# A change to a kernel

A Trainium2 kernel in raw Bass. Each change is traced through the code before it is run; then its result is given, and at the end why.

## The inputs

The reference program's inputs, by name, type and shape:

~~~text
x: float32 [12500, 64]
src: int32 [212500]
dst: int32 [212500]
edge_attr_32: float32 [212500, 32]
edge_type_200: int32 [212500]
L0_gnn_r: float32 [200, 64]
L0_gnn_W: float32 [64, 64]
L1_gnn_W1: float32 [64, 160]
L1_gnn_b1: float32 [64]
L1_gnn_W2: float32 [64, 64]
L1_gnn_b2: float32 [64]
L1_gnn_w_ih: float32 [192, 64]
L1_gnn_w_hh: float32 [192, 64]
L1_gnn_b_ih: float32 [192]
L1_gnn_b_hh: float32 [192]
L2_gnn_W1: float32 [64, 128]
L2_gnn_b1: float32 [128]
L2_gnn_W2: float32 [128, 64]
L2_gnn_b2: float32 [64]
L2_gnn_eps: float32 [1]
L3_gnn_W_l: float32 [64, 64]
L3_gnn_b_l: float32 [64]
L3_gnn_W_r: float32 [64, 64]
~~~

## The kernel

This version passes the check below. Parts that the changes do not touch are left out, as marked.

~~~python
from contextlib import ExitStack
import concourse.bass as bass
from concourse import mybir
ALU = mybir.AluOpType
ACT = mybir.ActivationFunctionType
AX_X = mybir.AxisListType.X
F32 = mybir.dt.float32
BF16 = mybir.dt.bfloat16
I32 = mybir.dt.int32
P = 128
N_NODES = 12500
N_EDGES = 212500
F = 64
EDGE_F = 32
HID = 128
J = 104
NP = J * P
JG = 4
GN = JG * P
GROUPS = J // JG
CHUNKS = 4
JC = J // CHUNKS
# ... lines 23 to 30 left out
PARTS = 2
PACK = P
BASE_MAX = NP - P
EPS = 1e-5
RING = 4
# ... lines 36 to 39 left out
def need(eng, sem, value):
    if not (isinstance(value, int) and value <= 0):
        eng.wait_ge(sem, value)
def first_then_loop(eng, n):
    yield 0
    with eng.Fori(1, n) as i:
        yield i
def gnn_kernel(nc, x_in, src_steps, src_cols, dst_cols, edge_t, w0bd, w1ab, w1c, w2b, wgate, bih, bhh,
               w21, b21, w22, b22, eps_in, wl3, wr3b, out):
    with ExitStack() as ctx:
        def sb(c, name, shape, dt=F32):
            return c.enter_context(nc.sbuf_tensor(name, shape, dt))
        def psum(c, name, shape, dt=F32):
            return c.enter_context(nc.psum_tensor(name, shape, dt))
        def lasting_sem(name):
            return ctx.enter_context(nc.semaphore(name))
        stage_sems = []
        def sem(name):
            stage_sems.append(nc.alloc_semaphore(name=name))
            return stage_sems[-1]
# ... lines 60 to 64 left out
        a_tab = nc.dram_tensor("a_tab", [NP, F], F32).ap()
        b_tab = nc.dram_tensor("b_tab", [NP, F], F32).ap()
        h2_tab = nc.dram_tensor("h2_tab", [NP, F], F32).ap()
        h3_tab = nc.dram_tensor("h3_tab", [NP, F], F32).ap()
        parts = [nc.dram_tensor(f"part{k}", [NP + P, F], F32).ap() for k in range(PARTS)]
        cnt_tab = nc.dram_tensor("cnt_tab", [J, P], F32).ap()
        def by_node(tab):
            return tab[0:NP, :].rearrange("(j p) f -> p j f", p=P)
        x_nm = sb(ctx, "x_nm", [P, J, F])
        h_nm = sb(ctx, "h_nm", [P, J, F])
        acc_t = sb(ctx, "acc_t", [P, NP])
# ... lines 76 to 80 left out
        dinv = sb(ctx, "dinv", [P, J])
        rcnt = sb(ctx, "rcnt", [P, J])
# ... lines 83 to 86 left out
        ident = sb(ctx, "ident", [P, P])
# ... lines 88 to 93 left out
        w0_sb = sb(ctx, "w0_sb", [P, P])
        w1ab_sb = sb(ctx, "w1ab_sb", [P, 2 * P])
# ... lines 96 to 98 left out
        bg_sb = sb(ctx, "bg_sb", [P, 4 * F])
        w21_sb = sb(ctx, "w21_sb", [F, HID])
        b21_sb = sb(ctx, "b21_sb", [HID, 1])
        w22_sb = sb(ctx, "w22_sb", [HID, F])
        b22_sb = sb(ctx, "b22_sb", [P, F])
        eps1 = sb(ctx, "eps1", [P, 1])
        wl3_sb = sb(ctx, "wl3_sb", [F, F])
        wr3_sb = sb(ctx, "wr3_sb", [F + 1, F])
        passed = lasting_sem("passed")
        def hold(eng, semaphore, value):
            if not (isinstance(value, int) and value <= 0):
                eng.wait_ge(semaphore, value)
                eng.sem_inc(passed, 1)
        slot_done = [[lasting_sem(f"slot_done{b}_{k}") for k in range(K)] for b in range(2)]
# ... lines 113 to 168 stand in the diff
        with ExitStack() as ph:
            norm = Norm(ph, 0, dinv)
            cols_i = sb(ph, "cols_i", [P, 2, TILES], I32)
            hi_b = sb(ph, "hi_b", [P, TILES], BF16)
            one_lo = sb(ph, "one_lo", [P, 2, P, K], BF16)
            one_hi = sb(ph, "one_hi", [P, 2, J, K], BF16)
            iota_k = sb(ph, "iota_k", [P, P, K], BF16)
            iota_i = sb(ph, "iota_i", [P, P], I32)
            pidx_i = sb(ph, "pidx_i", [P, 1], I32)
            zero_b = sb(ph, "zero_b", [P, J], BF16)
            bias_i = sb(ph, "bias_i", [P, 3 * F])
            range_p = sb(ph, "range_p", [P, 2, SUPERS])
            range_c = sb(ph, "range_c", [HALF, 2, 4])
            more_i = sb(ph, "more_i", [HALF, 2, 2], I32)
            rows = sb(ph, "rows", [1, 5, SUPERS])
            deg = sb(ph, "deg", [P, 3, J])
            ps_deg = psum(ph, "ps_deg", [P, 512])
            ps_t = psum(ph, "ps_t", [P, 4, P])
            ps_b = psum(ph, "ps_b", [P, 3, 2 * P])
            ids_in, x_loaded, w_loaded, biases_in = sem("ids_in"), sem("x_loaded"), sem("w_loaded"), sem("biases_in")
            iotas, zeros_ready, zeroed, idents = sem("iotas"), sem("zeros_ready"), sem("zeroed"), sem("idents")
            prep = sem("prep")
            ranges_ready, ranges_turned, range_cols, ranges_spread = (
                sem("ranges_ready"), sem("ranges_turned"), sem("range_cols"), sem("ranges_spread"))
            los, his, counted = sem("los"), sem("his"), sem("counted")
            zero_ready, codes_ready, deg_ready, deg_rooted = (
                sem("zero_ready"), sem("codes_ready"), sem("deg_ready"), sem("deg_rooted"))
            with nc.Block() as block:
                @block.sync
                def _(sp):
                    sp.dma_start(cols_i[:, 0, :], src_cols).then_inc(ids_in, 16)
                    sp.dma_start(cols_i[:, 1, :], dst_cols).then_inc(ids_in, 16)
                    sp.dma_start(x_nm[:, :, :], by_node(x_in)).then_inc(x_loaded, 16)
                    sp.wait_ge(zeros_ready, 1)
                    for k in range(PARTS):
                        sp.dma_start(parts[k].rearrange("(p j) f -> p (j f)", p=P),
                                     acc_t[:, 0:(J + 1) * F]).then_inc(zeroed, 16)
                    norm.store(sp, u_tab, 0)
                    sp.wait_ge(zeroed, 16 * PARTS)
                @block.gpsimd
                def _(pool):
                    pool.iota(iota_i[:, :], [[1, P]], base=0, channel_multiplier=0).then_inc(iotas, 1)
                    pool.iota(pidx_i[:, :], [[1, 1]], base=0, channel_multiplier=1).then_inc(iotas, 1)
                    pool.memset(zero_b[:, :], 0.0).then_inc(zero_ready, 1)
                    pool.memset(zero_t[:, :], 0.0).then_inc(zero_ready, 1)
                    pool.memset(acc_t[:, 0:(J + 1) * F], 0.0).then_inc(zeros_ready, 1)
                @block.scalar
                def _(act):
                    loads = ((w0_sb, w0bd), (w1ab_sb, w1ab), (w1c_sb, w1c), (w2_sb, w2b), (wg_sb, wgate),
                             (w21_sb, w21), (b21_sb, b21), (w22_sb, w22), (wl3_sb, wl3), (wr3_sb, wr3b))
                    for tile, source in loads:
                        act.dma_start(tile[:, :], source).then_inc(w_loaded, 16)
                    act.dma_start(b22_sb[:, :], b22.to_broadcast([P, F])).then_inc(w_loaded, 16)
                    act.dma_start(bias_i[:, :], bih.to_broadcast([P, 3 * F])).then_inc(biases_in, 16)
                    act.dma_start(bg_sb[:, 0:2 * F], bhh[:, 0:2 * F].to_broadcast([P, 2 * F])).then_inc(biases_in, 16)
                    act.dma_start(bg_sb[:, 3 * F:4 * F], bhh[:, 2 * F:3 * F].to_broadcast([P, F])).then_inc(biases_in, 16)
                    act.dma_start(eps1[:, :], eps_in.to_broadcast([P, 1])).then_inc(biases_in, 16)
                    act.wait_ge(w_loaded, 16 * (len(loads) + 1))
                    act.wait_ge(deg_ready, 1)
                    nc.scalar.activation(deg[:, 2, :], deg[:, 0, :], ACT.Sqrt).then_inc(deg_rooted, 1)
                    norm.activation(act)
                @block.vector
                def _(dve):
                    n = 0
                    def step(ins):
                        nonlocal n
                        n += 1
                        ins.then_inc(prep, 1)
# ... lines 237 to 268 left out
                    dve.tensor_reduce(range_p[:, 0, :], by_step, AX_X, ALU.min).then_inc(ranges_ready, 1)
                    dve.tensor_reduce(range_p[:, 1, :], by_step, AX_X, ALU.max).then_inc(ranges_ready, 1)
# ... lines 271 to 363 left out
        def before(eng, s):
# ... lines 365 to 369 left out
        with ExitStack() as ph:
# ... lines 371 to 387 left out
            win_in = [sem(f"l0_win_in{b}") for b in range(2)]
            win_x, rel_f, rel_ready, dst_spread, src_spread = (
                sem(f"l0_{n}") for n in ("win_x", "rel_f", "rel_ready", "dst_spread", "src_spread"))
            hot_ready, same_ready, dup_ready, ndup_ready, small, at_ready = (
                sem(f"l0_{n}") for n in ("hot_ready", "same_ready", "dup_ready", "ndup_ready", "small", "at_ready"))
            earlier_set = sem("l0_earlier_set")
            relx_ready, dstx_spread, hotx_ready, msgx_done = (
                sem(f"l0_{n}") for n in ("relx_ready", "dstx_spread", "hotx_ready", "msgx_done"))
            msg_main, msg_done, msg_copied, tot_done, tot_copied = (
                sem(f"l0_{n}") for n in ("msg_main", "msg_done", "msg_copied", "tot_done", "tot_copied"))
            with nc.Block() as block:
                @block.sync
                def _(sp):
                    for i in first_then_loop(sp, HALF):
                        for b in range(2):
                            s = 2 * i + b
                            base, more = window_parts(i, b, sp)
                            hold(sp, msg_done, s - 1)
                            sp.dma_start(u_win[:, b, :], u_tab[bass.ds(base, P), :]).then_inc(win_in[b], 16)
                            with sp.If(more > 0):
                                seen = before(sp, s)
                                with sp.Fori(0, more) as w:
                                    hold(sp, msg_main, s + 1)
                                    hold(sp, msgx_done, seen + w + 1)
                                    sp.dma_start(u_win[:, b, :],
                                                 u_tab[bass.ds(further(sp, base, w), P), :]).then_inc(win_x, 16)
                                    hold(sp, win_x, (seen + w + 1) * 16)
                @block.vector
                def _(dve):
# ... lines 417 to 425 left out
                    for i in first_then_loop(dve, HALF):
                        for b in range(2):
# ... lines 428 to 442 left out
                            dve.tensor_tensor(dup[:, :, :], same[:, b, :, :],
                                              ps_earlier[:, 0:1, :].to_broadcast([P, K, P]), ALU.mult).then_inc(dup_ready, 1)
                            need(dve, small, s)
                            dve.wait_ge(dup_ready, s + 1)
                            dve.tensor_reduce(ndup[:, 0, :], dup[:, :, :], AX_X, ALU.add).then_inc(ndup_ready, 1)
                            need(dve, at_ready, s)
                            dve.wait_ge(ndup_ready, s + 1)
                            dve.scalar_tensor_tensor(out=ndup[:, 1, :], in0=ndup[:, 0, :], scalar=0.0,
                                                     in1=spare[:, tiles], op0=ALU.is_gt, op1=ALU.mult).then_inc(small, 1)
                            for k in range(K - PARTS, K):
                                need(dve, slot_done[b][k], 16 * i)
                            dve.wait_ge(small, s + 1)
                            dve.tensor_tensor(row_at[:, b, :], ndup[:, 1, :], srcf[:, tiles], ALU.add).then_inc(at_ready, 1)
# ... lines 456 to 473 left out
                def _(pe):
# ... lines 475 to 497 left out
                    for i in first_then_loop(pe, HALF):
                        for b in range(2):
                            s = 2 * i + b
                            word = pe.value_load(meta[0:1, bass.ds(s, 1)], min_val=0, max_val=BASE_MAX * PACK + PACK - 1)
                            more = word % PACK
                            if not (isinstance(s, int) and s == 0):
# ... lines 504 to 511 left out
                            with pe.If(more > 0):
                                seen = before(pe, s)
                                with pe.Fori(0, more) as w:
                                    hold(pe, relx_ready, seen + w + 1)
                                    for k in range(K):
                                        last = pe.matmul(ps_dst[:, k, :], relxb[:, k:k + 1].to_broadcast([P, P]),
# ... lines 518 to 530 left out
                def _(act):
                    def copy_total(b, s, i_of):
                        act.wait_ge(tot_done, s + 1)
                        for k in range(K - PARTS, K):
                            hold(act, slot_done[b][k], 16 * i_of)
                        nc.scalar.activation(total[:, b, :, :], ps_tot[:, :, :], ACT.Copy).then_inc(tot_copied, 1)
                    for i in first_then_loop(act, HALF):
                        for b in range(2):
                            s = 2 * i + b
                            if not (isinstance(s, int) and s == 0):
# ... lines 541 to 543 left out
                            nc.scalar.activation(msg[:, b, :, :], ps_msg[:, b, :, :], ACT.Copy).then_inc(msg_copied, 1)
                    copy_total(1, SUPERS - 1, HALF - 1)
                @block.gpsimd
                def _(pool):
                    for i in first_then_loop(pool, HALF):
                        for b in range(2):
                            s = 2 * i + b
                            hold(pool, at_ready, s + 1)
                            hold(pool, tot_copied, s + 1)
                            for k in range(K):
                                if k >= PARTS:
                                    hold(pool, slot_done[b][k - PARTS], 16 * i + 16)
                                else:
                                    hold(pool, slot_done[1 - b][k + K - PARTS], 16 * i + (16 if b else 0))
                                pool.indirect_dma_start(
                                    parts[k % PARTS][:, :], bass.IndirectOffsetOnAxis(ap=row_at[:, b, k:k + 1], axis=0),
                                    total[:, b, k, :], None, compute_op=ALU.add).then_inc(slot_done[b][k], 16)
                    for b in range(2):
                        for k in range(K):
# ... lines 563 to 706 stand in the diff
                    s = RING * i + r
                    hold(sp, landed[r], LANDED * i)
                    sp.dma_start(idx[:, r, :], src_steps[bass.ds(s, 1), :, :].rearrange("s p k -> p (s k)")
                                 ).then_inc(idx_in[r], 16)
        def gather_rows(pool, idx, idx_in, table, dest, landed, used):
            for i in first_then_loop(pool, TURNS):
                for r in range(RING):
                    s = RING * i + r
                    hold(pool, used, s - RING + 1)
                    hold(pool, idx_in[r], 16 * i + 16)
                    for k in range(K):
                        pool.indirect_dma_start(
                            dest[:, r, k, :], None, table[:, :],
                            bass.IndirectOffsetOnAxis(ap=idx[:, r, k:k + 1], axis=0)).then_inc(landed[r], 16)
        end_stage()
        with ExitStack() as ph:
# ... lines 723 to 734 left out
            ps_dst = psum(ph, "ps_dst1", [P, K, P])
            ps_pre = psum(ph, "ps_pre", [P, 2, K, F])
            ps_seg = psum(ph, "ps_seg1", [P, 2, 4, P])
            ps_iota = psum(ph, "ps_iota1", [P, 4, P])
            idx_in, win_in, edge_in, landed = ([sem(f"l1_{n}{r}") for r in range(RING)]
                                               for n in ("idx_in", "win_in", "edge_in", "landed"))
            iota_set, cleared, ones_ready, win_x, rel_f, rel_ready, dst_spread, hot_t_ready, hot_ready = (
                sem(f"l1_{n}") for n in ("iota_set", "cleared", "ones_ready", "win_x", "rel_f", "rel_ready", "dst_spread",
                                         "hot_t_ready", "hot_ready"))
            relx_ready, dstx_spread, hotx_ready, prex_done, segx_hot, segx_done = (
                sem(f"l1_{n}") for n in ("relx_ready", "dstx_spread", "hotx_ready", "prex_done", "segx_hot", "segx_done"))
            pre_main, pre_done, pre_added, act_ready, seg_main, acc_done = (
                sem(f"l1_{n}") for n in ("pre_main", "pre_done", "pre_added", "act_ready", "seg_main", "acc_done"))
            with nc.Block() as block:
                @block.sync
                def _(sp):
                    for i in first_then_loop(sp, TURNS):
                        for r in range(RING):
# ... lines 753 to 755 left out
                            sp.dma_start(idx[:, r, :], src_steps[bass.ds(s, 1), :, :].rearrange("s p k -> p (s k)")
                                         ).then_inc(idx_in[r], 16)
                            hold(sp, pre_done, s - RING + 1)
                            sp.dma_start(edge[:, r, :], edge_t[:, bass.ds(s * ST, ST)]).then_inc(edge_in[r], 16)
                            sp.dma_start(b_win[:, r, :], b_tab[bass.ds(base, P), :]).then_inc(win_in[r], 16)
                            with sp.If(more > 0):
                                seen = before(sp, s)
                                with sp.Fori(0, more) as w:
                                    hold(sp, pre_main, s + 1)
                                    hold(sp, prex_done, seen + w + 1)
                                    sp.dma_start(b_win[:, r, :],
                                                 b_tab[bass.ds(further(sp, base, w), P), :]).then_inc(win_x, 16)
                                    hold(sp, win_x, (seen + w + 1) * 16)
                @block.gpsimd
                def _(pool):
                    gather_rows(pool, idx, idx_in, a_tab, a_rows, landed, pre_added)
                @block.vector
                def _(dve):
                    def one_hots(b, offsets):
                        return dve.tensor_tensor(hot[:, b, :, :], ps_iota[:, 0:1, :].to_broadcast([P, K, P]),
                                                 offsets[:, :, None].to_broadcast([P, K, P]), ALU.is_equal)
                    dve.tensor_copy(ps_iota[:, 0, :], iotab[:, :]).then_inc(iota_set, 1)
                    dve.memset(acc_t[:, :], 0.0).then_inc(cleared, 1)
# ... lines 779 to 788 left out
                    def accumulate(b, s, base):
                        cols = acc_t[0:F + 1, bass.ds(base, P)]
                        need(dve, acc_done, s)
                        dve.wait_ge(seg_main, s + 1)
                        dve.tensor_tensor(cols, cols, ps_seg[0:F + 1, b, 0, :], ALU.add).then_inc(acc_done, 1)
# ... lines 794 to 810 left out
                    for i in first_then_loop(dve, TURNS):
                        for r in range(RING):
# ... lines 813 to 850 left out
                            dve.tensor_tensor(pre[:, b, :, :], ps_pre[:, b, :, :], a_rows[:, r, :, :],
                                              ALU.add).then_inc(pre_added, 1)
# ... lines 853 to 929 left out
                def _(act):
                    act.wait_ge(ones_ready, 1)
                    for i in first_then_loop(act, TURNS):
                        for r in range(RING):
                            s = RING * i + r
                            b = r % 2
                            hold(act, pre_added, s + 1)
                            nc.scalar.activation(act_rows[:, b, :, 0:F], pre[:, b, :, :], ACT.Relu).then_inc(act_ready, 1)
        end_stage()
        with ExitStack() as ph:
            c5 = ExitStack()
            h_st = sb(c5, "h_st5", [P, 2, JG, F])
# ... lines 942 to 953 left out
            cnt_out, cnt_back, cnt_turned, cnt_copied, cnt_max = (
                sem(f"n2_{n}") for n in ("cnt_out", "cnt_back", "cnt_turned", "cnt_copied", "cnt_max"))
            acc_staged, staged, ha_done, ha_copied, g_done, g_biased, rz_ready, rh, pre_n, n_ready, d1, d2, d3, x_done = (
                sem(f"n2_{n}") for n in ("acc_staged", "staged", "ha_done", "ha_copied", "g_done", "g_biased", "rz_ready", "rh",
                                         "pre_n", "n_ready", "d1", "d2", "d3", "x_done"))
            with nc.Block() as block:
                @block.sync
                def _(sp):
                    sp.dma_start(cnt_tab.rearrange("(a j) p -> a (j p)", a=1), acc_t[F:F + 1, :]).then_inc(cnt_out, 16)
                    sp.wait_ge(cnt_out, 16)
                    sp.dma_start(cnt_j[:, :], cnt_tab).then_inc(cnt_back, 16)
                    sp.wait_ge(cnt_back, 16)
                @block.gpsimd
                def _(pool):
                    def blend(b, g):
                        cols = bass.ds(g * JG, JG)
# ... lines 970 to 1031 left out
                def _(dve):
# ... lines 1033 to 1036 left out
                    def finish(b, g):
                        cols = bass.ds(g * JG, JG)
# ... lines 1039 to 1062 left out
            norm = Norm(ph, 2, smalls_before=9 * CHUNKS)
            with nc.Block() as block:
                @block.vector
                def _(dve):
                    norm.vector(dve)
                @block.scalar
                def _(act):
                    norm.activation(act)
                @block.sync
                def _(sp):
                    norm.store(sp, h2_tab, 1)
        def edge_sums(layer, table):
            with ExitStack() as ph:
                idx = sb(ph, f"idx{layer}", [P, RING, K], I32)
                rows_of = sb(ph, f"h_rows{layer}", [P, RING, K, F])
# ... lines 1078 to 1086 left out
                with nc.Block() as block:
                    @block.sync
                    def _(sp):
                        load_indices(sp, idx, idx_in, landed)
                    @block.gpsimd
                    def _(pool):
                        gather_rows(pool, idx, idx_in, table, rows_of, landed, seg_done)
                    @block.vector
                    def _(dve):
# ... lines 1096 to 1102 left out
                        for i in first_then_loop(dve, TURNS):
                            for r in range(RING):
# ... lines 1105 to 1113 left out
                                cols = acc_t[0:F, bass.ds(base, P)]
# ... lines 1115 to 1156 left out
        with ExitStack() as ph:
            c6 = ExitStack()
            h_st = sb(c6, "h_st6", [P, 2, JG, F])
            z_t = sb(c6, "z_t", [F, 2, GN])
            hid = sb(c6, "hid", [HID, 2, GN])
            upd = sb(c6, "upd6", [P, 2, JG, F])
            ps_h = psum(c6, "ps_h6", [F, 2, GN])
            ps_hid = psum(c6, "ps_hid", [HID, 2, GN])
            ps_out = psum(c6, "ps_out6", [P, 2, 8, F])
            staged, turned, z_ready, hid_done, hid_ready, out_ready, upd_ready, x_done = (
                sem(f"n3_{n}") for n in ("staged", "turned", "z_ready", "hid_done", "hid_ready", "out_ready",
                                         "upd_ready", "x_done"))
            with nc.Block() as block:
                @block.gpsimd
                def _(pool):
                    for i in first_then_loop(pool, GROUPS // 2):
                        for b in range(2):
                            g = 2 * i + b
                            hold(pool, turned, g - 1)
                            pool.tensor_copy(h_st[:, b, :, :], h_nm[:, bass.ds(g * JG, JG), :]).then_inc(staged, 1)
                @block.tensor
                def _(pe):
                    def turn(b, g):
# ... lines 1180 to 1202 left out
                def _(act):
                    for i in first_then_loop(act, GROUPS // 2):
                        for b in range(2):
                            g = 2 * i + b
                            act.wait_ge(hid_done, g + 1)
                            need(act, out_ready, g - 1)
                            nc.scalar.activation(hid[:, b, :], ps_hid[:, b, :], ACT.Relu,
                                                 bias=b21_sb[:, 0:1]).then_inc(hid_ready, 1)
                @block.vector
                def _(dve):
                    def finish(b, g):
                        cols = bass.ds(g * JG, JG)
# ... lines 1215 to 1232 left out
            norm = Norm(ph, 3, smalls_before=13 * CHUNKS)
            with nc.Block() as block:
                @block.vector
                def _(dve):
                    norm.vector(dve)
                @block.scalar
                def _(act):
                    norm.activation(act)
                @block.sync
                def _(sp):
                    norm.store(sp, h3_tab, 2)
# ... lines 1244 to 1246 left out
        with ExitStack() as ph:
            h_st = sb(ph, "h_st7", [P, 2, JG, F])
            acc_st = sb(ph, "acc_st", [F, 2, GN])
            h_t = sb(ph, "h_t7", [F + 1, 2, GN])
# ... lines 1251 to 1254 left out
            ones_set, staged, acc_staged, turned, h_t_ready, l_done, r_done, meaned, summed, x_done, stored = (
                sem(f"n4_{n}") for n in ("ones_set", "staged", "acc_staged", "turned", "h_t_ready", "l_done", "r_done",
                                         "meaned", "summed", "x_done", "stored"))
            with nc.Block() as block:
                @block.gpsimd
                def _(pool):
                    for i in first_then_loop(pool, GROUPS // 2):
                        for b in range(2):
                            g = 2 * i + b
                            hold(pool, turned, g - 1)
                            pool.tensor_copy(h_st[:, b, :, :], h_nm[:, bass.ds(g * JG, JG), :]).then_inc(staged, 1)
                            hold(pool, l_done, g - 1)
                            pool.tensor_copy(acc_st[:, b, :], acc_t[0:F, bass.ds(g * GN, GN)]).then_inc(acc_staged, 1)
# ... lines 1268 to 1291 left out
                def _(act):
                    for i in first_then_loop(act, GROUPS // 2):
                        for b in range(2):
                            g = 2 * i + b
                            act.wait_ge(turned, g + 1)
                            need(act, r_done, g - 1)
                            nc.scalar.activation(h_t[0:F, b, :], ps_h[:, b, :], ACT.Copy).then_inc(h_t_ready, 1)
                @block.vector
                def _(dve):
                    dve.memset(h_t[F:F + 1, :, :], 1.0).then_inc(ones_set, 1)
                    for i in first_then_loop(dve, GROUPS // 2):
                        for b in range(2):
                            g = 2 * i + b
                            cols = bass.ds(g * JG, JG)
# ... lines 1306 to 1317 left out
                def _(sp):
                    for c in range(2):
                        cc = slice(c * (J // 2), (c + 1) * (J // 2))
                        sp.wait_ge(x_done, (c + 1) * GROUPS // 2)
                        sp.dma_start(by_node(out)[:, cc, :], x_nm[:, cc, :]).then_inc(stored, 16)
                    sp.wait_ge(stored, 32)
# ... lines 1324 to 1380 left out
~~~

## The check

Each version is built for the chip and then run in the instruction-level simulator with its race detector on. The run must end, and the outputs must be finite and agree with the reference within bounds. A version can fail by a data race, a semaphore race, a deadlock, NaN or inf, wrong values, a read of memory that it has not written, or a refusal by the build. The simulator fills memory that was never written with NaN and refuses most reads of bytes that still belong to an earlier tile.

## Change 1, to the kernel above

~~~diff
--- before.py
+++ after.py
@@ -113,56 +113,58 @@
         (centered, squared, var_ready, rooted, normed, table_stored, ln_small) = (
             lasting_sem(n) for n in ("centered", "squared", "var_ready", "rooted", "normed", "table_stored", "ln_small"))
         class Norm:
-            def __init__(self, c, turn, scale=None, smalls_before=0):
+            def __init__(self, c, turn, scale=None, smalls_before=0, bounds=None):
                 self.sq = sb(c, f"sq_{turn}", [P, J, F])
                 self.st = sb(c, f"st_{turn}", [P, 5, J])
                 self.scale = scale
                 self.chunks_before = turn * CHUNKS
-                self.smalls_before = smalls_before
+                self.smalls = smalls_before
+                bounds = bounds or [c * JC for c in range(CHUNKS + 1)]
+                self.chunks = [slice(bounds[c], bounds[c + 1]) for c in range(CHUNKS)]
+            def small(self, dve, ins):
+                ins.then_inc(ln_small, 1)
+                self.smalls += 1
+                dve.wait_ge(ln_small, self.smalls)
+            def center(self, dve, c):
+                st, cc = self.st, self.chunks[c]
+                width = cc.stop - cc.start
+                self.small(dve, dve.tensor_reduce(st[:, 0, cc], x_nm[:, cc, :], AX_X, ALU.add))
+                self.small(dve, dve.tensor_scalar(st[:, 1, cc], st[:, 0, cc], -1.0 / F, None, ALU.mult))
+                dve.tensor_tensor(h_nm[:, cc, :], x_nm[:, cc, :], st[:, 1, cc, None].to_broadcast([P, width, F]),
+                                  ALU.add).then_inc(centered, 1)
+            def variance(self, dve, c):
+                st, cc = self.st, self.chunks[c]
+                dve.wait_ge(squared, self.chunks_before + c + 1)
+                self.small(dve, dve.tensor_reduce(st[:, 2, cc], self.sq[:, cc, :], AX_X, ALU.add))
+                dve.tensor_scalar(st[:, 3, cc], st[:, 2, cc], 1.0 / F, EPS, ALU.mult, ALU.add).then_inc(var_ready, 1)
+            def rescale(self, dve, c):
+                st, cc = self.st, self.chunks[c]
+                width = cc.stop - cc.start
+                dve.wait_ge(rooted, self.chunks_before + c + 1)
+                self.small(dve, dve.reciprocal(st[:, 1, cc], st[:, 4, cc]))
+                if self.scale is not None:
+                    self.small(dve, dve.tensor_tensor(st[:, 1, cc], st[:, 1, cc], self.scale[:, cc], ALU.mult))
+                dve.scalar_tensor_tensor(out=h_nm[:, cc, :], in0=h_nm[:, cc, :], scalar=0.0,
+                                         in1=st[:, 1, cc, None].to_broadcast([P, width, F]), op0=ALU.max,
+                                         op1=ALU.mult).then_inc(normed, 1)
             def vector(self, dve):
-                st, before, n = self.st, self.chunks_before, self.smalls_before
-                parts_of = [slice(c * JC, (c + 1) * JC) for c in range(CHUNKS)]
-                for c, cc in enumerate(parts_of):
-                    dve.tensor_reduce(st[:, 0, cc], x_nm[:, cc, :], AX_X, ALU.add).then_inc(ln_small, 1)
-                    n += 1
-                    dve.wait_ge(ln_small, n)
-                    dve.tensor_scalar(st[:, 1, cc], st[:, 0, cc], -1.0 / F, None, ALU.mult).then_inc(ln_small, 1)
-                    n += 1
-                    dve.wait_ge(ln_small, n)
-                    dve.tensor_tensor(h_nm[:, cc, :], x_nm[:, cc, :], st[:, 1, cc, None].to_broadcast([P, JC, F]),
-                                      ALU.add).then_inc(centered, 1)
-                for c, cc in enumerate(parts_of):
-                    dve.wait_ge(squared, before + c + 1)
-                    dve.tensor_reduce(st[:, 2, cc], self.sq[:, cc, :], AX_X, ALU.add).then_inc(ln_small, 1)
-                    n += 1
-                    dve.wait_ge(ln_small, n)
-                    dve.tensor_scalar(st[:, 3, cc], st[:, 2, cc], 1.0 / F, EPS, ALU.mult,
-                                      ALU.add).then_inc(var_ready, 1)
-                for c, cc in enumerate(parts_of):
-                    dve.wait_ge(rooted, before + c + 1)
-                    dve.reciprocal(st[:, 1, cc], st[:, 4, cc]).then_inc(ln_small, 1)
-                    n += 1
-                    dve.wait_ge(ln_small, n)
-                    if self.scale is not None:
-                        dve.tensor_tensor(st[:, 1, cc], st[:, 1, cc], self.scale[:, cc], ALU.mult).then_inc(ln_small, 1)
-                        n += 1
-                        dve.wait_ge(ln_small, n)
-                    dve.scalar_tensor_tensor(out=h_nm[:, cc, :], in0=h_nm[:, cc, :], scalar=0.0,
-                                             in1=st[:, 1, cc, None].to_broadcast([P, JC, F]), op0=ALU.max,
-                                             op1=ALU.mult).then_inc(normed, 1)
+                for part in (self.center, self.variance, self.rescale):
+                    for c in range(CHUNKS):
+                        part(dve, c)
+            def square(self, act, c):
+                cc = self.chunks[c]
+                act.wait_ge(centered, self.chunks_before + c + 1)
+                nc.scalar.activation(self.sq[:, cc, :], h_nm[:, cc, :], ACT.Square).then_inc(squared, 1)
+            def root(self, act, c):
+                cc = self.chunks[c]
+                act.wait_ge(var_ready, self.chunks_before + c + 1)
+                nc.scalar.activation(self.st[:, 4, cc], self.st[:, 3, cc], ACT.Sqrt).then_inc(rooted, 1)
             def activation(self, act):
-                before = self.chunks_before
-                for c in range(CHUNKS):
-                    cc = slice(c * JC, (c + 1) * JC)
-                    act.wait_ge(centered, before + c + 1)
-                    nc.scalar.activation(self.sq[:, cc, :], h_nm[:, cc, :], ACT.Square).then_inc(squared, 1)
-                for c in range(CHUNKS):
-                    cc = slice(c * JC, (c + 1) * JC)
-                    act.wait_ge(var_ready, before + c + 1)
-                    nc.scalar.activation(self.st[:, 4, cc], self.st[:, 3, cc], ACT.Sqrt).then_inc(rooted, 1)
+                for part in (self.square, self.root):
+                    for c in range(CHUNKS):
+                        part(act, c)
             def store(self, sp, table, stored_before):
-                for c in range(CHUNKS):
-                    cc = slice(c * JC, (c + 1) * JC)
+                for c, cc in enumerate(self.chunks):
                     sp.wait_ge(normed, self.chunks_before + c + 1)
                     sp.dma_start(by_node(table)[:, cc, :], h_nm[:, cc, :]).then_inc(table_stored, 16)
                 sp.wait_ge(table_stored, 16 * CHUNKS * (stored_before + 1))
@@ -563,144 +565,162 @@
                             pool.wait_ge(slot_done[b][k], 16 * HALF)
         end_stage()
         with ExitStack() as ph:
-            sums = [acc_t[:, 0:J * F].rearrange("p (j f) -> p j f", f=F),
-                    acc_t[:, J * F:2 * J * F].rearrange("p (j f) -> p j f", f=F)]
-            c3 = ExitStack()
-            agg = sb(c3, "agg", [P, 2, JG, F])
-            agg_t = sb(c3, "agg_t", [P, 2, 2, P])
-            upd = sb(c3, "upd", [P, 2, JG, F])
-            ps_at = psum(c3, "ps_at", [P, 2, 4, P])
-            ps_out = psum(c3, "ps_out", [P, 2, 8, F])
-            HJ = J // 2
-            parts_in, pairs_added, agg_ready, agg_turned, agg_t_ready, out_ready, upd_ready, x_updated = (
-                sem(f"n0_{n}") for n in ("parts_in", "pairs_added", "agg_ready", "agg_turned", "agg_t_ready",
-                                         "out_ready", "upd_ready", "x_updated"))
-            part_in = [[sem(f"n0_part{k}_{c}") for c in range(2)] for k in range(PARTS)]
+            AB = 2
+            LAG = 11
+            ends = (7, 14, 20, GROUPS)
+            sums = [acc_t[:, k * J * F:(k + 1) * J * F].rearrange("p (j f) -> p j f", f=F) for k in range(PARTS)]
+            norm = Norm(ph, 1, smalls_before=5 * CHUNKS, bounds=[0] + [e * JG for e in ends])
+            agg = sb(ph, "agg", [P, 3, JG, F])
+            agg_t = sb(ph, "agg_t", [P, AB, 2, P])
+            upd = sb(ph, "upd", [P, 3, JG, F])
+            h_t = sb(ph, "h_t", [P, AB, 2, P])
+            ab = sb(ph, "ab", [P, 3, 2, JG, F])
+            ps_at = psum(ph, "ps_at", [P, AB, 4, P])
+            ps_out = psum(ph, "ps_out", [P, AB, 8, F])
+            ps_ht = psum(ph, "ps_ht", [P, AB, 4, P])
+            ps_ab = psum(ph, "ps_ab", [P, AB, 2, 4 * F])
+            agg_ready, agg_turned, agg_t_ready, out_ready, upd_ready, x_updated = (
+                sem(f"n0_{n}") for n in ("agg_ready", "agg_turned", "agg_t_ready", "out_ready", "upd_ready", "x_updated"))
+            turned, turned_copied, ab_done, ab_copied = (
+                sem(f"n0_{n}") for n in ("turned", "turned_copied", "ab_done", "ab_copied"))
+            part_in = [sem(f"n0_part_in{c}") for c in range(CHUNKS)]
+            ab_out = [sem(f"n0_ab_out{b}") for b in range(3)]
+            def chunk_of(g):
+                return sum(g >= e for e in ends)
             with nc.Block() as block:
                 @block.sync
                 def _(sp):
-                    for c in range(2):
+                    for c, cc in enumerate(norm.chunks):
                         for k in range(PARTS):
-                            sp.dma_start(sums[k][:, c * HJ:(c + 1) * HJ, :],
-                                         by_node(parts[k])[:, c * HJ:(c + 1) * HJ, :]).then_inc(part_in[k][c], 16)
+                            sp.dma_start(sums[k][:, cc, :], by_node(parts[k])[:, cc, :]).then_inc(part_in[c], 16)
+                    for g in range(GROUPS):
+                        sp.wait_ge(ab_copied, g + 1)
+                        for end, tab in enumerate((a_tab, b_tab)):
+                            rows_of = tab[g * GN:(g + 1) * GN, :].rearrange("(j p) f -> p j f", p=P)
+                            sp.dma_start(rows_of, ab[:, g % 3, end, :, :]).then_inc(ab_out[g % 3], 16)
+                    for b in range(3):
+                        sp.wait_ge(ab_out[b], 32 * len(range(b, GROUPS, 3)))
+                @block.gpsimd
+                def _(pool):
+                    def update(g):
+                        cols = slice(g * JG, (g + 1) * JG)
+                        pool.wait_ge(upd_ready, g + 1)
+                        pool.tensor_tensor(x_nm[:, cols, :], x_nm[:, cols, :], upd[:, g % 3, :, :],
+                                           ALU.add).then_inc(x_updated, 1)
+                    for g in range(GROUPS):
+                        cols = slice(g * JG, (g + 1) * JG)
+                        pool.wait_ge(part_in[chunk_of(g)], 16 * PARTS)
+                        if g >= 3:
+                            pool.wait_ge(agg_turned, g - 2)
+                        pool.tensor_tensor(agg[:, g % 3, :, :], sums[0][:, cols, :], sums[1][:, cols, :],
+                                           ALU.add).then_inc(agg_ready, 1)
+                        if g >= 2:
+                            update(g - 2)
+                    update(GROUPS - 2)
+                    update(GROUPS - 1)
                 @block.vector
                 def _(dve):
-                    for c in range(2):
-                        for k in (0, 1):
-                            dve.wait_ge(part_in[k][c], 16)
-                    def update(b, g):
+                    for g in range(GROUPS):
                         dve.wait_ge(out_ready, g + 1)
-                        dve.tensor_tensor(upd[:, b, :, :], ps_out[:, b, 0:JG, :],
-                                          dinv[:, bass.ds(g * JG, JG), None].to_broadcast([P, JG, F]),
+                        if g >= 3:
+                            dve.wait_ge(x_updated, g - 2)
+                        dve.tensor_tensor(upd[:, g % 3, :, :], ps_out[:, g % AB, 0:JG, :],
+                                          dinv[:, g * JG:(g + 1) * JG, None].to_broadcast([P, JG, F]),
                                           ALU.mult).then_inc(upd_ready, 1)
-                        dve.wait_ge(upd_ready, g + 1)
-                        cols = bass.ds(g * JG, JG)
-                        dve.tensor_tensor(x_nm[:, cols, :], x_nm[:, cols, :], upd[:, b, :, :],
-                                          ALU.add).then_inc(x_updated, 1)
-                    for i in first_then_loop(dve, GROUPS // 2):
-                        for b in range(2):
-                            g = 2 * i + b
-                            cols = bass.ds(g * JG, JG)
-                            need(dve, agg_turned, g - 1)
-                            dve.tensor_tensor(agg[:, b, :, :], sums[0][:, cols, :], sums[1][:, cols, :],
-                                              ALU.add).then_inc(agg_ready, 1)
-                            if not (isinstance(g, int) and g == 0):
-                                update(1 - b, g - 1)
-                    update(1, GROUPS - 1)
+                        for c, end in enumerate(ends[:-1]):
+                            if g == end + 1:
+                                dve.wait_ge(x_updated, end)
+                                norm.center(dve, c)
+                            if g == end + 2:
+                                norm.variance(dve, c)
+                            if g == end + 3:
+                                norm.rescale(dve, c)
                     dve.wait_ge(x_updated, GROUPS)
+                    norm.center(dve, CHUNKS - 1)
+                    norm.variance(dve, CHUNKS - 1)
+                    norm.rescale(dve, CHUNKS - 1)
                 @block.tensor
                 def _(pe):
-                    for i in first_then_loop(pe, GROUPS // 2):
-                        for b in range(2):
-                            g = 2 * i + b
-                            pe.wait_ge(agg_ready, g + 1)
-                            need(pe, agg_t_ready, g - 1)
-                            for q in range(2):
-                                last = pe.transpose(ps_at[:, b, q, :],
-                                                    agg[:, b, 2 * q:2 * q + 2, :].rearrange("p a f -> p (a f)"),
-                                                    ident[:, :])
-                            last.then_inc(agg_turned, 1)
-                            pe.wait_ge(agg_t_ready, g + 1)
-                            need(pe, upd_ready, g - 1)
-                            for q in range(2):
-                                last = pe.matmul(ps_out[:, b, 2 * q:2 * q + 2, :].rearrange("p a f -> p (a f)"),
-                                                 agg_t[:, b, q, :], w0_sb[:, :], start=True, stop=True)
-                            last.then_inc(out_ready, 1)
+                    def turn_sum(g):
+                        pe.wait_ge(agg_ready, g + 1)
+                        if g >= AB:
+                            pe.wait_ge(agg_t_ready, g - AB + 1)
+                        for q in range(2):
+                            last = pe.transpose(ps_at[:, g % AB, q, :],
+                                                agg[:, g % 3, 2 * q:2 * q + 2, :].rearrange("p a f -> p (a f)"),
+                                                ident[:, :])
+                        last.then_inc(agg_turned, 1)
+                    def layer_out(g):
+                        pe.wait_ge(agg_t_ready, g + 1)
+                        if g >= AB:
+                            pe.wait_ge(upd_ready, g - AB + 1)
+                        for q in range(2):
+                            last = pe.matmul(ps_out[:, g % AB, 2 * q:2 * q + 2, :].rearrange("p a f -> p (a f)"),
+                                             agg_t[:, g % AB, q, :], w0_sb[:, :], start=True, stop=True)
+                        last.then_inc(out_ready, 1)
+                    def turn_h(g):
+                        pe.wait_ge(normed, CHUNKS + chunk_of(g) + 1)
+                        if g >= AB:
+                            pe.wait_ge(turned_copied, g - AB + 1)
+                        for q in range(2):
+                            j = g * JG + 2 * q
+                            last = pe.transpose(ps_ht[:, g % AB, q, :],
+                                                h_nm[:, j:j + 2, :].rearrange("p a f -> p (a f)"), ident[:, :])
+                        last.then_inc(turned, 1)
+                    def ends_of(g):
+                        pe.wait_ge(turned_copied, g + 1)
+                        if g >= AB:
+                            pe.wait_ge(ab_copied, g - AB + 1)
+                        for q in range(2):
+                            last = pe.matmul(ps_ab[:, g % AB, q, :], h_t[:, g % AB, q, :], w1ab_sb[:, :],
+                                             start=True, stop=True)
+                        last.then_inc(ab_done, 1)
+                    for t in range(GROUPS + LAG + 1):
+                        if t < GROUPS:
+                            turn_sum(t)
+                        if LAG <= t < GROUPS + LAG:
+                            turn_h(t - LAG)
+                        if 1 <= t <= GROUPS:
+                            layer_out(t - 1)
+                        if t > LAG:
+                            ends_of(t - LAG - 1)
                 @block.scalar
                 def _(act):
-                    for i in first_then_loop(act, GROUPS // 2):
-                        for b in range(2):
-                            g = 2 * i + b
-                            act.wait_ge(agg_turned, g + 1)
-                            need(act, out_ready, g - 1)
-                            nc.scalar.activation(agg_t[:, b, :, :], ps_at[:, b, 0:2, :], ACT.Copy).then_inc(agg_t_ready, 1)
-            c3.close()
-            norm = Norm(ph, 1, smalls_before=5 * CHUNKS)
-            h_st = sb(ph, "h_st", [P, 2, JG, F])
-            h_t = sb(ph, "h_t", [P, 2, 2, P])
-            ab = sb(ph, "ab", [P, 2, 2, JG, F])
-            ps_ht = psum(ph, "ps_ht", [P, 2, 4, P])
-            ps_ab = psum(ph, "ps_ab", [P, 2, 2, 4 * F])
-            staged, turned, turned_copied, ab_done, ab_copied = (
-                sem(f"n1_{n}") for n in ("staged", "turned", "turned_copied", "ab_done", "ab_copied"))
-            ab_out = [sem(f"n1_ab_out{b}") for b in range(2)]
-            with nc.Block() as block:
-                @block.vector
-                def _(dve):
-                    norm.vector(dve)
-                    for i in first_then_loop(dve, GROUPS // 2):
-                        for b in range(2):
-                            g = 2 * i + b
-                            dve.wait_ge(ab_done, g + 1)
-                            need(dve, ab_out[b], 32 * i)
-                            dve.tensor_copy(ab[:, b, :, :, :].rearrange("p e (q c) f -> p q e (c f)", c=2),
-                                            ps_ab[:, b, :, :].rearrange("p q (e m) -> p q e m", e=2)
-                                            ).then_inc(ab_copied, 1)
-                @block.gpsimd
-                def _(pool):
-                    pool.wait_ge(normed, 2 * CHUNKS)
-                    for i in first_then_loop(pool, GROUPS // 2):
-                        for b in range(2):
-                            g = 2 * i + b
-                            hold(pool, turned, g - 1)
-                            pool.tensor_copy(h_st[:, b, :, :], h_nm[:, bass.ds(g * JG, JG), :]).then_inc(staged, 1)
-                @block.tensor
-                def _(pe):
-                    for i in first_then_loop(pe, GROUPS // 2):
-                        for b in range(2):
-                            g = 2 * i + b
-                            pe.wait_ge(staged, g + 1)
-                            need(pe, turned_copied, g - 1)
-                            for q in range(2):
-                                last = pe.transpose(ps_ht[:, b, q, :],
-                                                    h_st[:, b, 2 * q:2 * q + 2, :].rearrange("p a f -> p (a f)"),
-                                                    ident[:, :])
-                            last.then_inc(turned, 1)
-                            pe.wait_ge(turned_copied, g + 1)
-                            need(pe, ab_copied, g - 1)
-                            for q in range(2):
-                                last = pe.matmul(ps_ab[:, b, q, :], h_t[:, b, q, :], w1ab_sb[:, :], start=True, stop=True)
-                            last.then_inc(ab_done, 1)
-                @block.scalar
-                def _(act):
-                    norm.activation(act)
-                    for i in first_then_loop(act, GROUPS // 2):
-                        for b in range(2):
-                            g = 2 * i + b
-                            act.wait_ge(turned, g + 1)
-                            need(act, ab_done, g - 1)
-                            nc.scalar.activation(h_t[:, b, :, :], ps_ht[:, b, 0:2, :], ACT.Copy).then_inc(turned_copied, 1)
-                @block.sync
-                def _(sp):
-                    for i in first_then_loop(sp, GROUPS // 2):
-                        for b in range(2):
-                            g = 2 * i + b
-                            hold(sp, ab_copied, g + 1)
-                            for end, tab in enumerate((a_tab, b_tab)):
-                                rows_of = tab[bass.ds(g * GN, GN), :].rearrange("(j p) f -> p j f", p=P)
-                                sp.dma_start(rows_of, ab[:, b, end, :, :]).then_inc(ab_out[b], 16)
-                    for b in range(2):
-                        sp.wait_ge(ab_out[b], 32 * (GROUPS // 2))
+                    def keep_sum(g):
+                        act.wait_ge(agg_turned, g + 1)
+                        if g >= AB:
+                            act.wait_ge(out_ready, g - AB + 1)
+                        nc.scalar.activation(agg_t[:, g % AB, :, :], ps_at[:, g % AB, 0:2, :],
+                                             ACT.Copy).then_inc(agg_t_ready, 1)
+                    def keep_h(g):
+                        act.wait_ge(turned, g + 1)
+                        if g >= AB:
+                            act.wait_ge(ab_done, g - AB + 1)
+                        nc.scalar.activation(h_t[:, g % AB, :, :], ps_ht[:, g % AB, 0:2, :],
+                                             ACT.Copy).then_inc(turned_copied, 1)
+                    def keep_ends(g):
+                        act.wait_ge(ab_done, g + 1)
+                        if g >= 3:
+                            act.wait_ge(ab_out[g % 3], 32 * (g // 3))
+                        nc.scalar.activation(ab[:, g % 3, :, :, :].rearrange("p e (q c) f -> p q e (c f)", c=2),
+                                             ps_ab[:, g % AB, :, :].rearrange("p q (e m) -> p q e m", e=2),
+                                             ACT.Copy).then_inc(ab_copied, 1)
+                    for t in range(GROUPS + LAG + 2):
+                        if t < GROUPS:
+                            keep_sum(t)
+                        if LAG <= t < GROUPS + LAG:
+                            keep_h(t - LAG)
+                        if t >= LAG + 2:
+                            keep_ends(t - LAG - 2)
+                        for c, end in enumerate(ends[:-1]):
+                            if t == end + 2:
+                                norm.square(act, c)
+                            if t == end + 3:
+                                norm.root(act, c)
+                        if t == GROUPS + 1:
+                            norm.square(act, CHUNKS - 1)
+                        if t == GROUPS + 2:
+                            norm.root(act, CHUNKS - 1)
         def load_indices(sp, idx, idx_in, landed):
             for i in first_then_loop(sp, TURNS):
                 for r in range(RING):
~~~

### Trace

1. The diff, hunk by hunk.
   - `Norm.__init__` gains `bounds`, keeps `self.smalls` as running state, and builds `self.chunks`.
   - `vector` and `activation` are split into `center`, `variance`, `rescale`, `square` and `root`. They touch `x_nm`, `st`, `sq`, `h_nm`, `self.scale`, `ln_small`, `centered`, `squared`, `var_ready`, `rooted` and `normed`.
   - `store` uses `self.chunks`.
   - The two blocks after layer 0 become one. `agg`, `upd` and `ab` have 3 slots; `agg_t`, `h_t` and four PSUM tensors have 2. `h_st` is gone.
   - `part_in` becomes one semaphore per chunk, and `ab_out` has three.
   - Pool now adds the two parts and updates `x_nm`. VectorE makes `upd` and runs the norm between groups. TensorE turns sums and, `LAG = 11` trips later, `h_nm`. ScalarE makes all the PSUM copies except `upd`.

2. Norm counts. With `scale`, one chunk makes 2 + 1 + 2 = 5 `small` calls, so turn 0 ends at 20, which is `5 * CHUNKS`. Turn 1 makes 4 per chunk and ends at 36, the next `smalls_before=9 * CHUNKS`. Each `small` waits on its own total, and only VectorE increments `ln_small`, so interleaving the parts cannot confuse it. `normed` rises by one per `rescale`, so it stands at exactly 4 when the new block starts.

3. Chunk bounds. `GROUPS` is 104 // 4 = 26 and `ends` is (7, 14, 20, 26), so the bounds are [0, 28, 56, 80, 104]. `chunk_of(6)` is 0, `chunk_of(7)` is 1 and `chunk_of(25)` is 3. Groups 0 to 6 are columns 0 to 27, so group and chunk agree.

4. Space. `ps_at`, `ps_out`, `ps_ht` and `ps_ab` take 4096 bytes per partition each, 16384 in all, which is all eight 2 KiB banks. Could another PSUM tensor be live? The printed ones belong to phase stacks; the left-out allocations cannot be checked. A slot index picks one bank in each tensor: for example, `ps_ab[:, b, :, :]` is 2 × 256 × 4 = 2048 bytes. In SBUF, `sums[1]` ends at 2 × 6656 = 13312, which is `NP`, the width of `acc_t`. The new buffers are a few KiB each.

5. Loads. Both parts of chunk c add 16 to `part_in[c]`, and Pool waits for `16 * PARTS` = 32. Can 32 be met with one transfer unfinished? Each DMA gives at most 16, and the Trainium skill's DMA page says that the full count means the data has landed. Two full counts are needed, so this closes.

6. Pool and VectorE slots. `agg` slot g % 3 was last used by g - 3, and `pool.wait_ge(agg_turned, g - 2)` says that group was turned. `upd` slot g % 3 is freed by `dve.wait_ge(x_updated, g - 2)`. Pool touches SBUF only (`sums`, `agg`, `x_nm`, `upd`), so its lack of a PSUM port does not matter. Before `center` of chunk 0, `dve.wait_ge(x_updated, end)` at g = 8 asks for 7 updates. `update(6)` runs in Pool trip 8, after `agg(8)`. No loop closes there.

7. First trips on TensorE. At t = 0 it does `turn_sum(0)`. At t = 1 it does `turn_sum(1)`, then `layer_out(0)`. In general `layer_out(t - 1)` follows `turn_sum(t)`. `turn_sum(t)` needs `agg_t_ready` at t - 1, which `keep_sum(t - 2)` gives. `keep_sum(t)` needs `out_ready` at t - 1, given by `layer_out(t - 2)` in TensorE trip t - 1. These run forward up to t = 10, where `layer_out(9)` brings `out_ready` to 10.

8. The norm of chunk 0 on VectorE, `end` = 7. `center` is at g = 8, `variance` at g = 9 and `rescale` at g = 10. ScalarE does `square` at t = 9 after `keep_sum(9)`, and `root` at t = 10 after `keep_sum(10)`. Could ScalarE be the blocker? `keep_sum(10)` waits for `agg_turned` 11 (TensorE trip 10) and `out_ready` 9 (trip 9). Both arrive, `var_ready` comes from VectorE trip 9, so `root` for chunk 0 is not stuck.

9. Trip t = 11 on TensorE, the first with `turn_h`. Is `normed` available by then? The order in the trip is `turn_sum(11)`, then `turn_h(0)` under `if LAG <= t < GROUPS + LAG:`, and only then `layer_out(10)` under `if 1 <= t <= GROUPS:`.
   - `turn_h(0)` begins with `pe.wait_ge(normed, CHUNKS + chunk_of(g) + 1)`, that is, `normed` >= 5. It stands at 4.
   - The fifth increment is `rescale` of chunk 0, which VectorE issues at `if g == end + 3:`, g = 10.
   - Trip g = 10 opens with `dve.wait_ge(out_ready, g + 1)`, that is, `out_ready` >= 11.
   - The eleventh `out_ready` comes from `layer_out(10)`, which stands behind `turn_h(0)` on TensorE.

10. Can anything break that ring? `normed` is incremented only in `rescale`, and every `rescale` of this block for chunk 0 is the one at g = 10. `out_ready` is incremented only in `layer_out`. Each engine runs its own instruction stream, and a semaphore wait blocks what follows in it; the Trainium skill's reordering on TensorE concerns weight loads pulled ahead of matmuls, and MATMULs stay in program order. `layer_out(10)` cannot overtake the wait. TensorE waits for VectorE, and VectorE for TensorE, on every schedule.

11. The others then stall. Pool waits in trip 12 for `upd_ready` 11, which `upd(10)` would give, and ScalarE finally waits for `turned` or `agg_turned`. Nothing else feeds the two semaphores.

12. Remaining places. `ab` slot g % 3: `32 * (g // 3)` counts the earlier uses of that slot, so g = 3 waits for 32, both transfers of group 0. The final waits use `32 * len(range(b, GROUPS, 3))`: 9, 9 and 8 uses. The `ab` copy has partition plus three free dims on both sides, with c and f adjacent in memory. `h_t` and `ps_ht` slots are guarded by `ab_done` and `turned_copied` at g - 1. `h_nm` turned directly is ordered by `normed`. None of these is reached before the ring.

13. Weighing. No race shows before trip 11: `x_nm`, `agg`, `upd`, `agg_t`, `ps_at` and `ps_out` are each guarded in both directions. The full PSUM is a possible refusal only if an unseen tensor is live. The ring `turn_h(0)` → `normed` 5 → `out_ready` 11 → `layer_out(10)` → `turn_h(0)` is certain, so the forecast is a deadlock in the new block at TensorE trip 11.

Verdict before the run: it deadlocks (chance of passing: 3 in 100).

### Result

The version deadlocked.

~~~text
DeadlockException: Deadlock detected!
simulate(): machine quiescent with 11 timeline(s) still parked — deadlock:
  Core 0: DVE waits for PE, PE waits for DVE.
  The program has branches, so an instruction said to be still to come may never run.
  Core 0: DVE is stuck at I-2213 (EventSemaphore, just before kernel.py:627): n0_out_ready (Sem127) is 10 and must be >= 11. PE I-2398 (Matmult, kernel.py:658) would add 1, but comes 4 instructions after I-2393, where PE is stuck; 15 more instructions would add to it.
  Core 0: PE is stuck at I-2393 (Matmult, kernel.py:667): normed (Sem121) is 4 and must be >= 5. DVE I-2218 (TensorScalarPtr, kernel.py:147) would add 1, but comes 3 instructions after I-2213, where DVE is stuck; 11 more instructions would add to it.
  Core 0: PL is stuck at I-2103 (TensorTensor, kernel.py:608): n0_upd_ready (Sem128) is 10 and must be >= 11. DVE I-2214 (TensorTensor, kernel.py:627) would add 1, but comes 1 instruction after I-2213, where DVE is stuck; 15 more instructions would add to it.
  Core 0: ACT is stuck at I-2757 (Activation, kernel.py:699): n0_turned (Sem130) is 0 and must be >= 1. PE I-2394 (Matmult, kernel.py:667) would add 1, but comes 1 instr
~~~

## Trying a fix

Step 9 found this ring: PE stuck at line 667 is `turn_h(0)`, `normed` 4 below 5, and DVE at `n0_out_ready` 10 below 11 needs `layer_out(10)`. `LAG` must put the first turn in trip 12; that also moves `turn_h(7)` behind `layer_out(17)`. The message is cut.

~~~diff
--- before.py
+++ after.py
@@ -567,5 +567,5 @@
         with ExitStack() as ph:
             AB = 2
-            LAG = 11
+            LAG = 12
             ends = (7, 14, 20, GROUPS)
             sums = [acc_t[:, k * J * F:(k + 1) * J * F].rearrange("p (j f) -> p j f", f=F) for k in range(PARTS)]
~~~

`turn_h(0)`, `turn_h(7)`, `turn_h(14)` and `turn_h(20)` fall in trips 12, 19, 26 and 32. Their `rescale` calls need `layer_out` up to 10, 17, 23 and 25, issued by trips 11, 18, 24 and 26. ScalarE's `root` trips are 10, 17, 23 and 28, reachable before those waits. Both pipelines still drain through expressions in `LAG`, and no buffer or count changes. The remaining risk is an unexecuted half: the `ab` copy, or a race in left-out lines. Chance of passing: 88 in 100.

The patched version passed the check.

The patched version ran to its end, so with `LAG = 12` no ring closes at any of the four chunks, and the part that the deadlock had hidden passed too; it was not run on a chip. The patch cures the fault and places each turn of `h_nm`, and the work that follows from it, one trip later. The cause's "must" is too strong: moving `layer_out(t - 1)` above `turn_h(t - LAG)` would also serve by the code, though no run tested it.

## Why change 1 failed

The rule comes from the code: each engine passes its waits in program order, so no wait may stand ahead of work on the same engine that its producer needs. The Trainium skill's reordering on TensorE covers only weight loads pulled ahead of matmuls, so a chip would hang too (not run). Before the change all of layer 0 stood in an earlier block than the norm, so no `layer_out` work could follow a wait on it.

The trace in hindsight. The forecast was right. Steps 9 and 10 decided it, and both hold. The result narrows step 11: of "`turned` or `agg_turned`" ScalarE is parked on `n0_turned`, since `agg_turned` 12 was already given by `turn_sum(11)`. Step 4's doubt about another live PSUM tensor rested on left-out lines; the version built, and the patched version passed with the same tensors. That pass also bears out steps 5 and 12 on the loads, the `ab` slots and the `ab` copy. The trace stopped at chunk 0 and did not test chunk 1, where the same ring would close at t = 18.

To carry over. When a software pipeline is skewed by a constant lag, test for each chunk boundary that the lagged wait comes after the last same-engine step that feeds its producer, counting order within the trip.
